# A change to a kernel

A Trainium2 kernel in raw Bass. Each change is traced through the code before it is run; then its result is given, and at the end why.

## The inputs

The reference program's inputs, by name, type and shape:

~~~text
x: float32 [2, 512, 128]
ctx_1024: float32 [2, 77, 128]
L0_xattn_W_q: float32 [128, 1024]
L0_xattn_W_kv: float32 [128, 2048]
L0_xattn_W_out: float32 [1024, 128]
L0_xattn_ln_gamma: float32 [128]
L0_xattn_ln_beta: float32 [128]
L0_ffn_Wg: float32 [128, 8]
L0_ffn_bg: float32 [8]
L0_ffn_W1: float32 [8, 128, 512]
L0_ffn_b1: float32 [8, 512]
L0_ffn_W3: float32 [8, 128, 512]
L0_ffn_b3: float32 [8, 512]
L0_ffn_W2: float32 [8, 512, 128]
L0_ffn_b2: float32 [8, 128]
~~~

## The kernel

This version passes the check below. Parts that the changes do not touch are left out, as marked.

~~~python
from contextlib import ExitStack
import concourse.bass as bass
from concourse import mybir
F32 = mybir.dt.float32
F32R = mybir.dt.float32r
ALU = mybir.AluOpType
ACT = mybir.ActivationFunctionType
AX = mybir.AxisListType
P = 128
BANK = 512
EPS = 1e-5
HALF_ROOT = -0.5
E_BASE = 2.718281828459045
def build(nc, x, ctx_in, w_q, w_kv, w_out, gamma, beta, w_g, b_g, w_1, b_1, w_3, b_3, w_2, b_2, out):
    B, S, D = x.shape
    M = ctx_in.shape[1]
    INNER = w_q.shape[1]
    DH = 64
    H = INNER // DH
    PAIRS = H // 2
    E = w_1.shape[0]
    FF = w_1.shape[2]
    FC = FF // P
    T = B * S // P
    TB = S // P
    HM = H * M
    CH = -(-HM // P)
    N = B * S
    SCALE = DH ** -0.5
    assert D == P and TB * P == BANK and E == 8
    ctx = ExitStack()
    with ctx:
        def sb(name, shape, dt=F32):
            return ctx.enter_context(nc.sbuf_tensor(name, shape, dt))
        def sem(name):
            return ctx.enter_context(nc.semaphore(name))
        psum = ctx.enter_context(nc.psum_tensor("psum", [P, 8, BANK], F32))
        ident = sb("ident", [P, P])
        neg_half = sb("neg_half", [P, T])
        euler = sb("euler", [P, TB, E])
        x_sb = sb("x_sb", [P, T, P])
# ... lines 42 to 44 left out
        wout_sb = sb("wout_sb", [P, PAIRS, P])
        wg_sb = sb("wg_sb", [P, E])
        bg_sb = sb("bg_sb", [P, E])
        VECS = 2 * E * FC + E + 2
# ... lines 49 to 57 left out
        vT = sb("vT", [P, PAIRS, B * M])
        g_hi = sb("g_hi", [P, B, HM], F32R)
        g_lo = sb("g_lo", [P, B, HM], F32R)
        voT = sb("voT", [P, B, HM])
        vo = sb("vo", [P, B, CH, P])
        stats = sb("stats", [P, T, 6])
        mv = sb("mv", [P, T, 2])
        rstd = sb("rstd", [P, T])
        xn = sb("xn", [P, T, P])
        xnT = sb("xnT", [P, T, P])
        xn_hi = sb("xn_hi", [P, T, P], F32R)
        xn_lo = sb("xn_lo", [P, T, P], F32R)
# ... lines 70 to 74 left out
        x2 = sb("x2", [P, T, P])
        xf = sb("xf", [P, T, P])
        xfT = sb("xfT", [P, N])
        xf_hi = sb("xf_hi", [P, N], F32R)
        xf_lo = sb("xf_lo", [P, N], F32R)
        lg = sb("lg", [P, TB, E])
# ... lines 81 to 89 left out
        combT = sb("combT", [E, N])
        comb_dram = nc.dram_tensor("comb_scratch", [E, N], F32, kind="Internal")
        cb = sb("cb", [P, E, N])
        b1_now = sb("b1_now", [P, FC])
        w_raw = sb("w_raw", [P, FC, 3, P])
        w_hi = sb("w_hi", [P, FC, 3, P], F32R)
        w_lo = sb("w_lo", [P, FC, 3, P], F32R)
        HB = 4
        old_prob = prob[:, :, :].rearrange("p n c -> p (n c)")
        silu, h, y_c = (old_prob[:, 2 * BANK * i:2 * BANK * (i + 1)].rearrange("p (n c) -> p n c", n=2) for i in range(3))
        h_hi, h_lo = (g[:, :, :].rearrange("p b c -> p (b c)")[:, 0:HB * BANK].rearrange("p (n c) -> p n c", n=HB)
                      for g in (g_hi, g_lo))
        acc = sb("acc", [P, 2, BANK])
        ld = {n: sem("ld_" + n) for n in ("x0", "x1", "ctx", "wq", "wk", "wv", "wout", "router", "vecs")}
        ident_ok = sem("ident_ok")
# ... lines 105 to 107 left out
        pre_act = sem("pre_act")
        pre_dve = sem("pre_dve")
        ln_stat = sem("ln_stat")
# ... lines 111 to 116 stand in the diff
        s_exp = sem("s_exp")
        s_rcp = sem("s_rcp")
        s_norm = sem("s_norm")
        st_mm = sem("st_mm")
        st_free = sem("st_free")
        x2_ok = sem("x2_ok")
        xf_hi_ok = sem("xf_hi_ok")
        xf_lo_ok = sem("xf_lo_ok")
        r_act = sem("r_act")
        r_exp1 = sem("r_exp1")
        r_dve = sem("r_dve")
        r_pr = sem("r_pr")
        comb_ok = sem("comb_ok")
        comb_st = sem("comb_st")
        cb_first = sem("cb_first")
        cb_ok = sem("cb_ok")
        raw_ok = [sem(f"raw_ok{c}") for c in range(FC)]
        hi_w = sem("hi_w")
        w_split = sem("w_split")
        b1_ok = sem("b1_ok")
        g1a = sem("g1a")
        g1b = sem("g1b")
        silu_ok = sem("silu_ok")
        gate_ok = sem("gate_ok")
        hhi_ok = sem("hhi_ok")
        hlo_ok = sem("hlo_ok")
# ... lines 143 to 148 stand in the diff
        stored = sem("stored")
# ... lines 150 to 159 stand in the diff
            plan += [("g", i)] + ([("xnT", i // 2)] if i % 2 and i // 2 < B else [])
        emptied_by = {"ctxT": "a", "vecs": "a", "wqT": "a", "kT": "a", "g": "ad", "xnT": "a"}
        PB = 8
        def empties(n, who):
# ... lines 164 to 186 stand in the diff
        block = ctx.enter_context(nc.Block())
        @block.sync
        def _(sp):
            x_v = x.rearrange("b (t p) d -> p (b t) d", p=P)
            sp.dma_start(x_sb[:, 0:TB, :], x_v[:, 0:TB, :]).then_inc(ld["x0"], 16)
# ... lines 192 to 197 left out
            sp.dma_start(wkv_sb[:, INNER:2 * INNER], w_kv[:, INNER:2 * INNER]).then_inc(ld["wv"], 16)
            sp.dma_start(wout_sb[:, :, :], w_out.rearrange("(c p) d -> p c d", p=P)).then_inc(ld["wout"], 16)
            sp.dma_start(wg_sb[:, :], w_g[:, :]).then_inc(ld["router"], 16)
            sp.dma_start(bg_sb[:, :], b_g.partition_broadcast(P)).then_inc(ld["router"], 16)
            def load_expert(e):
# ... lines 203 to 209 stand in the diff
            load_expert(0)
            load_expert(1)
            for b in range(B):
                half = slice(b * BANK, (b + 1) * BANK)
                sp.wait_ge(st_free, slot[("combT", b)] + 1)
                sp.dma_start(comb_dram[:, half], combT[:, half]).then_inc(comb_st, 16)
                sp.wait_ge(comb_st, 16 * (b + 1))
                for e in range(E):
                    sp.dma_start(cb[:, e, half], comb_dram[e:e + 1, half].partition_broadcast(P)).then_inc(cb_ok if e else cb_first, 16)
            with sp.Fori(2, E) as e:
                load_expert(e)
            out_v = out.rearrange("b (t p) d -> p (b t) d", p=P)
            for b in range(B):
                sp.wait_ge(o_ok, b + 1)
                sp.dma_start(out_v[:, b * TB:(b + 1) * TB, :], xn[:, b * TB:(b + 1) * TB, :]).then_inc(stored, 16)
            sp.wait_ge(stored, 16 * B)
        @block.gpsimd
        def _(pool):
            pool.memset(ident[:, :], 0.0).then_inc(ident_z, 1)
            pool.wait_ge(ident_z, 1)
            pool.affine_select(out=ident[:, :], in_=ident[:, :], compare_op=ALU.not_equal, fill=1.0,
                               base=0, pattern=[[-1, P]], channel_multiplier=1).then_inc(ident_ok, 1)
            pool.memset(neg_half[:, :], HALF_ROOT).then_inc(const_ok, 1)
            pool.memset(lower[:, :, :], 1.0).then_inc(const_ok, 1)
            pool.wait_ge(const_ok, 2)
            pool.affine_select(out=lower[:, :, :], in_=lower[:, :, :], compare_op=ALU.is_gt, fill=0.0,
# ... lines 236 to 255 stand in the diff
                pool.tensor_tensor(x2[:, t, :], x_sb[:, t, :], xf[:, t, :], ALU.add).then_inc(x2_ok, 1)
            for t in range(T):
# ... lines 258 to 284 stand in the diff
                    lo_part(e, c)
                accumulate(e - 1)
                for c in range(FC // 2):
                    lo_part(e + 1, c)
# ... lines 289 to 295 stand in the diff
            act.dma_start(x_sb[:, TB:T, :], x.rearrange("b (t p) d -> p (b t) d", p=P)[:, TB:T, :]).then_inc(ld["x1"], 16)
            act.dma_start(wq_sb[:, :], w_q[:, :]).then_inc(ld["wq"], 16)
            for n, (kind, i) in enumerate(plan):
                bank = psum[:, n % PB, :]
                act.wait_ge(pre_mm, n + 1)
                if kind == "ctxT":
                    ins = act.activation(ctxT[:, :], bank[:, 0:B * M], ACT.Copy)
# ... lines 303 to 306 left out
                elif kind == "kT":
                    g = kv_groups[i]
                    ins = act.activation(kT[:, g.start:g.stop, :],
                                         bank[:, 0:len(g) * B * M].rearrange("p (a m) -> p a m", a=len(g)), ACT.Copy)
                elif kind == "xnT":
                    if i == 0:
                        act.wait_ge(pre_act, place[("vecs", 0)] + 1)
                    for dst in (xn_hi, xnT):
                        ins = act.activation(dst[:, TB * i:TB * i + TB, :], bank.rearrange("p (a d) -> p a d", d=P),
# ... lines 316 to 333 stand in the diff
            def empty_xfT(b):
                half = slice(b * BANK, (b + 1) * BANK)
                act.wait_ge(st_mm, slot[("xfT", b)] + 1)
                act.activation(xf_hi[:, half], stage_bank(("xfT", b)), ACT.Copy).then_inc(xf_hi_ok, 1)
                act.activation(xfT[:, half], stage_bank(("xfT", b)), ACT.Copy).then_inc(st_free, 1)
            def exps(t):
                act.wait_ge(s_sub, t + 1)
                act.activation(prob[:, t % NP_, :], prob[:, t % NP_, :], ACT.Exp).then_inc(s_exp, 1)
            for i, g in enumerate(kv_groups):
                empty_stage(("vT", i), vT[:, g.start:g.stop, :],
                            stage_bank(("vT", i))[:, 0:len(g) * B * M].rearrange("p (a m) -> p a m", a=len(g)))
# ... lines 345 to 354 stand in the diff
                ins = act.activation(dst[:, full[0]:full[-1] + 1, :], src[:, 0:len(full), :], ACT.Copy)
                if len(full) < len(g):
                    c = g[-1]
                    ins = act.activation(dst[0:rows(c), c, :], src[0:rows(c), len(full), :], ACT.Copy)
                ins.then_inc(st_free, 1)
# ... lines 360 to 362 left out
            exps(2)
            for t in range(T):
                for i, g in enumerate(pt_groups):
                    act.wait_ge(st_mm, slot[("pT", t, i)] + 1)
# ... lines 367 to 391 stand in the diff
                    if j == 0:
# ... lines 393 to 416 stand in the diff
            hi_part(2 * FC * E - 1, (2 * FC - 1) % HB)
        @block.vector
        def _(dve):
            def copy_bank(n, kind, i):
                bank = psum[:, n % PB, :]
# ... lines 422 to 433 stand in the diff
                    stat[0] += 1
# ... lines 435 to 471 stand in the diff
                chain[0] += 1
                dve.wait_ge(s_dve, chain[0])
                dve.reciprocal(rowsum[:, t, :], rowsum[:, t, :]).then_inc(s_rcp, 1)
            for t in range(T):
                dve.wait_ge(s_mm, t + 1)
# ... lines 477 to 481 left out
                dve.tensor_tensor(heads(t), scores(t),
                                  negmax[:, t, :].rearrange("p (h o) -> p h o", o=1).broadcast_to([P, H, M]),
                                  ALU.add).then_inc(s_sub, 1)
                if t - LAG_T - 1 >= 0:
                    dve.wait_ge(x2_ok, t - LAG_T)
# ... lines 487 to 494 stand in the diff
            def link(ins):
                ins.then_inc(r_dve, 1)
# ... lines 497 to 500 left out
            def xf_lo_part(b):
                half = slice(b * BANK, (b + 1) * BANK)
                dve.wait_ge(xf_hi_ok, b + 1)
                dve.wait_ge(st_free, slot[("xfT", b)] + 1)
                dve.tensor_tensor(xf_lo[:, half], xfT[:, half], xf_hi[:, half].bitcast(F32), ALU.subtract).then_inc(xf_lo_ok, 1)
            def shift_logits(b):
                lgb = logit[b]
                dve.wait_ge(st_free, slot[("logits", b)] + 1)
                link(dve.tensor_tensor(lgb[:, :, :], lgb[:, :, :],
                                       bg_sb[:, :].rearrange("p (o e) -> p o e", o=1).broadcast_to([P, TB, E]), ALU.add))
                link(dve.tensor_reduce(red[:, :], lgb[:, :, :], AX.X, ALU.max))
                dve.tensor_tensor(expo[b][:, :, :], lgb[:, :, :], over_e(red[:, :]), ALU.subtract).then_inc(r_pr, 1)
            def rank_logits(b):
                lgb = logit[b]
                for t in range(TB):
                    other = lgb[:, t, :].rearrange("p (o e) -> p o e", o=1).broadcast_to([P, E, E])
                    me = lgb[:, t, :].rearrange("p (e o) -> p e o", o=1).broadcast_to([P, E, E])
                    dve.tensor_tensor(cmp_a[:, t * E:(t + 1) * E, :], other, me, ALU.is_gt).then_inc(r_dve, 1)
                    dve.tensor_tensor(cmp_b[:, t * E:(t + 1) * E, :], other, me, ALU.is_equal).then_inc(r_dve, 1)
                    route[0] += 2
                dve.wait_ge(r_dve, route[0])
                low4 = lower[:, :, :].rearrange("p e f -> p (e f)").rearrange("p (o n) -> p o n", o=1).broadcast_to([P, TB, E * E])
                b4 = cmp_b[:, :, :].rearrange("p (t e) f -> p t (e f)", t=TB)
                link(dve.tensor_tensor(b4, b4, low4, ALU.mult))
                link(dve.tensor_tensor(cmp_a[:, :, :], cmp_a[:, :, :], cmp_b[:, :, :], ALU.add))
                link(dve.tensor_reduce(rank[:, :, :].rearrange("p t e -> p (t e)"), cmp_a[:, :, :], AX.X, ALU.add))
                link(dve.tensor_scalar(rank[:, :, :], rank[:, :, :], 2.0, None, ALU.is_lt))
            def combine_weights(b):
                prb = expo[b]
                dve.wait_ge(r_exp1 if b else r_act, 1)
                link(dve.tensor_reduce(red[:, :], prb[:, :, :], AX.X, ALU.add))
                link(dve.reciprocal(red[:, :], red[:, :]))
                link(dve.tensor_tensor(prb[:, :, :], prb[:, :, :], over_e(red[:, :]), ALU.mult))
                link(dve.tensor_tensor(prb[:, :, :], prb[:, :, :], rank[:, :, :], ALU.mult))
                link(dve.tensor_reduce(red[:, :], prb[:, :, :], AX.X, ALU.add))
                link(dve.tensor_scalar(red[:, :], red[:, :], 1e-6, None, ALU.add))
                link(dve.reciprocal(red[:, :], red[:, :]))
                dve.tensor_tensor(comb[:, b * TB:(b + 1) * TB, :], prb[:, :, :], over_e(red[:, :]), ALU.mult).then_inc(comb_ok, 1)
# ... lines 539 to 560 stand in the diff
                                         op0=ALU.add, op1=ALU.mult).then_inc(y_used, 1)
            def gate(e, j, c):
                u = 2 * FC * e + j
                if not isinstance(u, int) or u >= 2:
                    dve.wait_ge(hlo_ok, u - 1)
                dve.wait_ge(g1b, u + 1)
                dve.wait_ge(silu_ok, u + 1)
                dve.scalar_tensor_tensor(out=h[:, j % 2, :], in0=psum[:, 2 + j % 2, :],
# ... lines 569 to 593 stand in the diff
                dve.tensor_tensor(xn[:, half, :], x2[:, half, :], psum[:, 6 + b, :].rearrange("p (t d) -> p t d", d=P),
                                  ALU.add).then_inc(o_ok, 1)
        @block.tensor
        def _(pe):
            def mm3(dst, w_h, w_l, m_h, m_l):
# ... lines 599 to 605 stand in the diff
                        if who in emptied_by[plan[n - PB][0]]:
                            pe.wait_ge(s, empties(n - PB, who))
                return psum[:, n % PB, :]
            def both_parities(banks, g, done, left, right):
# ... lines 610 to 619 stand in the diff
                    if i == 0:
                        pe.wait_ge(pre_act, empties(place[("wqT", PAIRS // 4 - 1)], "a"))
                    if par == 0:
                        both_parities([open_pre(n), open_pre(n + 1)], g, pre_mm, wqT, kT)
                    continue
                bank = open_pre(n)
# ... lines 626 to 642 left out
                else:
                    if i == 0:
                        pe.wait_ge(ld["wk"], 16)
                        pe.wait_ge(pre_act, 1)
                    for k, pair in enumerate(kv_groups[i]):
                        ins = pe.matmul(bank[:, k * B * M:(k + 1) * B * M], wkv_sb[:, pair * P:(pair + 1) * P],
                                        ctxT[:, :], start=True, stop=True)
                ins.then_inc(pre_mm, 1)
# ... lines 651 to 657 stand in the diff
                    cols = slice(k * BANK, min((k + 1) * BANK, HM))
                    ins = mm3(psum[:, 3 * (t % 2) + k, 0:cols.stop - cols.start], xn_hi[:, t, :], xn_lo[:, t, :],
                              g_hi[:, b, cols], g_lo[:, b, cols])
                ins.then_inc(s_mm, 1)
            def open_stage(key):
# ... lines 663 to 688 stand in the diff
                ins.then_inc(st_mm, 1)
            def router_mm(kind, b):
                bank = open_stage((kind, b))
                if kind == "xfT":
                    pe.wait_ge(ln_out, 2 * T + TB * (b + 1))
                elif kind == "logits":
                    pe.wait_ge(st_free, slot[("xfT", b)] + 1)
                else:
                    pe.wait_ge(comb_ok, b + 1)
                for k in range(TB):
                    t = TB * b + k
                    if kind == "xfT":
                        ins = pe.transpose(bank[:, k * P:(k + 1) * P], xf[:, t, :], ident[:, :])
                    elif kind == "logits":
                        ins = pe.matmul(bank[:, k * E:(k + 1) * E], xfT[:, t * P:(t + 1) * P], wg_sb[:, :],
                                        start=True, stop=True)
                    else:
# ... lines 706 to 720 stand in the diff
                        pe.wait_ge(st_free, slot[("pT", t, c // 4)] + 1)
# ... lines 722 to 766 stand in the diff
            for j in range(2 * FC):
                if j + LAG < 2 * FC:
# ... lines 769 to 775 stand in the diff
_INS = ['x', 'ctx_1024', 'L0_xattn_W_q', 'L0_xattn_W_kv', 'L0_xattn_W_out', 'L0_xattn_ln_gamma', 'L0_xattn_ln_beta',
        'L0_ffn_Wg', 'L0_ffn_bg', 'L0_ffn_W1', 'L0_ffn_b1', 'L0_ffn_W3', 'L0_ffn_b3', 'L0_ffn_W2', 'L0_ffn_b2']
# ... lines 778 to 796 left out
~~~

## The check

Each version is built for the chip and then run in the instruction-level simulator with its race detector on. The run must end, and the outputs must be finite and agree with the reference within bounds. A version can fail by a data race, a semaphore race, a deadlock, NaN or inf, wrong values, a read of memory that it has not written, or a refusal by the build. The simulator fills memory that was never written with NaN and refuses most reads of bytes that still belong to an earlier tile. The race detector takes semaphore waits and drains, with what follows from them, as order. Queue order serves between TensorE's matmuls and transposes, except in the row-tile case below; on another engine it does not order a compute instruction's write after an earlier compute instruction's read, whatever the distance. It also counts as data races, when nothing orders them, two engines on one PSUM bank and 32-partition quadrant, reads included; two matmuls from different row tiles of one tiling mode into one bank and quadrant; and two Pool instructions in which different Q7 cores both read or both write the same 16 partitions, the cores being counted from each operand's start partition. A wait on an engine's compute instruction covers its earlier compute instructions. Most reads of SBUF or PSUM bytes last written under another tensor's name are refused, padding included.

## Change 1, to the kernel above

~~~diff
--- before.py
+++ after.py
@@ -111,6 +111,7 @@
         ln_mv = sem("ln_mv")
         ln_pool = sem("ln_pool")
         ln_out = sem("ln_out")
+        xn_ok = [sem(f"xn_ok{b}") for b in range(B)]
         s_mm = sem("s_mm")
         s_dve = sem("s_dve")
         s_sub = sem("s_sub")
@@ -143,6 +144,7 @@
         g2_ok = sem("g2_ok")
         y_used = sem("y_used")
         acc_z = sem("acc_z")
+        acc_last = sem("acc_last")
         acc_ok = sem("acc_ok")
         o_mm = sem("o_mm")
         o_ok = sem("o_ok")
@@ -150,10 +152,10 @@
         PER = BANK // (B * M)
         kv_groups = [range(i, min(i + PER, PAIRS)) for i in range(0, PAIRS, PER)]
         h_groups = [(par, g) for g in kv_groups for par in range(2)]
-        def head_cols(a, b, par, g):
-            return a[:, b, :].rearrange("p (k two m) -> p two k m", two=2, m=M)[:, par, g.start:g.stop, :]
-        def bank_heads(bank, b, g):
-            return bank[:, 0:len(g) * B * M].rearrange("p (h b m) -> p h b m", b=B, m=M)[:, :, b, :]
+        def head_cols(a, par, g):
+            return a[:, :, (par * PAIRS + g.start) * M:(par * PAIRS + g.stop) * M]
+        def bank_heads(bank, g):
+            return bank[:, 0:len(g) * B * M].rearrange("p (b n) -> p b n", b=B)
         plan = [("ctxT", 0)] + [("kT", i) for i in range(len(kv_groups))] + [("wqT", i) for i in range(PAIRS // 4)]
         plan += [("vecs", 0)]
         for i in range(len(h_groups)):
@@ -164,23 +166,36 @@
             return sum(who in emptied_by[k] for k, _ in plan[:n + 1])
         place = {key: n for n, key in enumerate(plan)}
         assert len(h_groups) >= 2 * B
-        ROUTE_AT = {T - 3: "xfT", T - 2: "logits"}
-        FIRST_ORDER = [(0, 0), (1, 0), (2, 0), (0, 1), (1, 1), (2, 1), (3, 0), (3, 1)]
-        FIRST_DONE = [1 + max(j for j, (c, _) in enumerate(FIRST_ORDER) if c == k) for k in range(FC)]
+        WARM_UP = 16
         LAG_T = 3
         ORDER = [(j // 2, j % 2) for j in range(2 * FC)]
+        FIRST_ORDER = [(0, 0), (1, 0), (2, 0), (3, 0), (2, 1), (3, 1), (0, 1), (1, 1)]
+        LAST_ORDER = [(0, 0), (0, 1), (1, 0), (1, 1), (2, 0), (3, 0), (2, 1), (3, 1)]
+        assert FC == 4
+        FIRST_SPLIT = [2, 3, 0, 1]
+        def order_of(e):
+            return {0: FIRST_ORDER, E - 1: LAST_ORDER}.get(e, ORDER) if isinstance(e, int) else ORDER
+        def split_count(e, c):
+            return FIRST_SPLIT.index(c) + 1 if isinstance(e, int) and e == 0 else FC * e + (c + 1)
+        def split_in(parts, tokens_part, e, c):
+            if isinstance(e, int) and e == 0 and c < 2:
+                return tokens_part[:, 3 * c:3 * c + 3, :]
+            return parts[:, c, :, :]
+        halves = [range(0, TB), range(TB, T)]
+        norms = [halves[0], halves[1], halves[0], halves[1], halves[0], range(TB, T - 1), range(T - 1, T)]
+        normed_by = [sum(len(g) for g in norms[:n + 1]) for n in range(len(norms))]
         vo_groups = [(b, range(i, min(i + 4, CH))) for b in range(B) for i in range(0, CH, 4)]
         stage = [("vT", i) for i in range(len(kv_groups))] + [("voT", i) for i in range(len(h_groups))]
         stage += [("vo", i) for i in range(len(vo_groups))]
         pt_groups = [range(i, min(i + 4, CH)) for i in range(0, CH, 4)]
         for t in range(T):
-            stage += [("pT", t, i) for i in range(len(pt_groups))] + [("y", t)]
-            if t in ROUTE_AT:
-                stage += [(ROUTE_AT[t], 0)]
+            stage += [("pT", t, i) for i in range(len(pt_groups))] + ([("logits", 0)] if t == T - 2 else []) + [("y", t)]
+            if t == T - 3:
+                stage += [("xfT", 0)]
         stage += [("xfT", 1), ("logits", 1), ("combT", 0), ("combT", 1)]
         slot = {key: n for n, key in enumerate(stage)}
         def stage_bank(key):
-            return psum[:, 6 + slot[key] % 2, :]
+            return psum[:, 7 - slot[key] % 2, :]
         def rows(c):
             return min(P, HM - c * P)
         RANKED = 2 + 2 * TB
@@ -203,7 +218,7 @@
                 for c in range(FC):
                     cols = slice(c * P, (c + 1) * P)
                     if not isinstance(e, int) or e > 0:
-                        sp.wait_ge(w_split, FC * e + (c + 1 - FC))
+                        sp.wait_ge(w_split, split_count(e - 1, c))
                     sp.dma_start(w_raw[:, c, 0, :], w_1[bass.ds(e, 1), :, cols].rearrange("a k n -> (a k) n")).then_inc(raw_ok[c], 16)
                     sp.dma_start(w_raw[:, c, 1, :], w_3[bass.ds(e, 1), :, cols].rearrange("a k n -> (a k) n")).then_inc(raw_ok[c], 16)
                     sp.dma_start(w_raw[:, c, 2, :], w_2[bass.ds(e, 1), cols, :].rearrange("a k n -> (a k) n")).then_inc(raw_ok[c], 16)
@@ -236,20 +251,27 @@
                                base=0, pattern=[[1, E], [-1, E]], channel_multiplier=0).then_inc(const_ok, 1)
             pool.memset(euler[:, :, :], E_BASE).then_inc(const_ok, 1)
             pool.memset(acc[:, :, :], 0.0).then_inc(acc_z, 1)
-            groups = [0]
-            def rstd_step(tiles):
-                n = groups[0]
-                groups[0] += 1
-                pool.wait_ge(ln_mv, TB * (n + 1))
+            def norm(n, src, dst):
+                tiles = slice(norms[n].start, norms[n].stop)
+                pool.wait_ge(ln_mv, normed_by[n])
                 pool.tensor_scalar(rstd[:, tiles], mv[:, tiles, 1], EPS, None, ALU.add).then_inc(ln_pool, 1)
                 pool.wait_ge(ln_pool, 2 * n + 1)
                 pool.tensor_tensor(rstd[:, tiles], rstd[:, tiles], neg_half[:, tiles], ALU.pow).then_inc(ln_pool, 1)
-            first, second = slice(0, TB), slice(TB, T)
-            for tiles in (first, second, first, second):
-                rstd_step(tiles)
+                pool.wait_ge(ln_pool, 2 * n + 2)
+                for t in norms[n]:
+                    pool.tensor_scalar(dst[:, t, :], src[:, t, :], mv[:, t, 0:1], rstd[:, t:t + 1],
+                                       ALU.subtract, ALU.mult).then_inc(ln_out, 1)
+            norm(0, x_sb, xn)
+            norm(1, x_sb, xn)
+            norm(2, xn, xn)
+            norm(3, xn, xn)
+            second = slice(TB, T)
+            pool.wait_ge(pre_act, empties(place[("xnT", 1)], "a"))
+            pool.tensor_tensor(xn_lo[:, second, :], xnT[:, second, :], xn_hi[:, second, :].bitcast(F32),
+                               ALU.subtract).then_inc(xn_ok[1], 1)
             def lo_part(e, c):
-                pool.wait_ge(hi_w, FC * e + (c + 1))
-                pool.tensor_tensor(w_lo[:, c, :, :], w_raw[:, c, :, :], w_hi[:, c, :, :].bitcast(F32),
+                pool.wait_ge(hi_w, split_count(e, c))
+                pool.tensor_tensor(split_in(w_lo, xn_lo, e, c), w_raw[:, c, :, :], split_in(w_hi, xn_hi, e, c).bitcast(F32),
                                    ALU.subtract).then_inc(w_split, 1)
             def add_x(t):
                 pool.wait_ge(st_free, slot[("y", t)] + 1)
@@ -258,27 +280,32 @@
                 if t >= LAG_T:
                     add_x(t - LAG_T)
                 if t - LAG_T == TB - 1:
-                    rstd_step(first)
+                    norm(4, x2, xf)
+                if 4 <= t < 6:
+                    lo_part(0, FIRST_SPLIT[t - 4])
                 pool.wait_ge(s_rcp, t + 1)
                 pool.tensor_tensor(prob[:, t % NP_, :].rearrange("p (h m) -> p h m", h=H),
                                    prob[:, t % NP_, :].rearrange("p (h m) -> p h m", h=H),
                                    rowsum[:, t, :].rearrange("p (h o) -> p h o", o=1).broadcast_to([P, H, M]),
                                    ALU.mult).then_inc(s_norm, 1)
-                if LAG_T <= t < LAG_T + FC:
-                    lo_part(0, t - LAG_T)
-            for t in range(T - LAG_T, T):
+            lo_part(0, FIRST_SPLIT[2])
+            for t in range(T - LAG_T, T - 1):
                 add_x(t)
-            rstd_step(second)
+            lo_part(0, FIRST_SPLIT[3])
+            norm(5, x2, xf)
+            add_x(T - 1)
+            norm(6, x2, xf)
+            lo_part(1, 0)
             pool.wait_ge(r_pr, 2)
             pool.tensor_tensor(expo[1][:, :, :], euler[:, :, :], expo[1][:, :, :], ALU.pow).then_inc(r_exp1, 1)
             pool.wait_ge(acc_z, 1)
             pool.sem_inc(acc_ok, 2)
-            def accumulate(e):
-                for b in range(B):
+            def accumulate(e, halves=range(B)):
+                for b in halves:
                     pool.wait_ge(y_used, 2 * e + (b + 3))
                     pool.wait_ge(acc_ok, 2 * e + (b + 1))
                     pool.tensor_tensor(acc[:, b, :], acc[:, b, :], y_c[:, b, :], ALU.add).then_inc(acc_ok, 1)
-            for c in range(FC // 2):
+            for c in range(1, FC // 2):
                 lo_part(1, c)
             with pool.Fori(1, E - 1) as e:
                 for c in range(FC // 2, FC):
@@ -289,7 +316,7 @@
             for c in range(FC // 2, FC):
                 lo_part(E - 1, c)
             accumulate(E - 2)
-            accumulate(E - 1)
+            accumulate(E - 1, [0])
         @block.scalar
         def _(act):
             act.dma_start(ctx_sb[:, :, :], ctx_in.rearrange("b m d -> m b d")).then_inc(ld["ctx"], 16)
@@ -316,18 +343,18 @@
                                              ACT.Identity, scale=gamma_sb, bias=beta_sb)
                 else:
                     par, g = h_groups[i]
-                    for b in range(B):
-                        ins = act.activation(head_cols(g_hi, b, par, g), bank_heads(bank, b, g), ACT.Copy, scale=SCALE)
+                    ins = act.activation(head_cols(g_hi, par, g), bank_heads(bank, g), ACT.Copy, scale=SCALE)
                 ins.then_inc(pre_act, 1)
             def logits_of(b):
                 return stage_bank(("logits", b))[:, 0:TB * E].rearrange("p (t e) -> p t e", e=E)
-            def w_hi_part(e, c, past=None):
+            def w_hi_part(e, c):
                 act.wait_ge(raw_ok[c], 48 * e + 48)
-                if past is not None:
-                    act.wait_ge(g2_ok, HB + past)
-                elif not isinstance(e, int) or e > 0:
+                if isinstance(e, int) and e == 0:
+                    if c < 2:
+                        act.wait_ge(s_mm, T)
+                elif not isinstance(e, int) or e > 1 or c >= 2:
                     act.wait_ge(g2_ok, HB + 2 * FC * e + (2 * c + 2 - 2 * FC))
-                act.activation(w_hi[:, c, :, :], w_raw[:, c, :, :], ACT.Copy).then_inc(hi_w, 1)
+                act.activation(split_in(w_hi, xn_hi, e, c), w_raw[:, c, :, :], ACT.Copy).then_inc(hi_w, 1)
             def empty_stage(key, dst, src):
                 act.wait_ge(st_mm, slot[key] + 1)
                 act.activation(dst, src, ACT.Copy).then_inc(st_free, 1)
@@ -345,10 +372,9 @@
             exps(0)
             for i, (par, g) in enumerate(h_groups):
                 act.wait_ge(st_mm, slot[("voT", i)] + 1)
-                for b in range(B):
-                    ins = act.activation(head_cols(voT, b, par, g), bank_heads(stage_bank(("voT", i)), b, g), ACT.Copy)
-                ins.then_inc(st_free, 1)
-            exps(1)
+                act.activation(head_cols(voT, par, g), bank_heads(stage_bank(("voT", i)), g), ACT.Copy).then_inc(st_free, 1)
+                if i == 3:
+                    exps(1)
             def empty_chunks(key, g, dst):
                 full = [c for c in g if rows(c) == P]
                 src = stage_bank(key).rearrange("p (a d) -> p a d", d=P)
@@ -367,25 +393,26 @@
                     if i == 0 and t >= 2:
                         act.wait_ge(st_mm, slot[("y", t - 2)] + 1)
                     empty_chunks(("pT", t, i), g, probT[:, t % 2])
-                if t == T - 1:
+                if t == T - 2:
+                    empty_stage(("logits", 0), lg[:, :, :], logits_of(0))
+                if t < T - 1:
+                    empty_stage(("y", t), xf[:, t, :], stage_bank(("y", t))[:, 0:P])
+                if t + LAG_T < T:
+                    exps(t + LAG_T)
+                if t == T - 3:
+                    empty_xfT(0)
+                if t in (1, 2, 5, 6):
+                    w_hi_part(0, FIRST_SPLIT[{1: 0, 2: 1, 5: 2, 6: 3}[t]])
+                if t == T - 2:
                     act.wait_ge(r_pr, 1)
                     act.activation(pr[:, :, :], pr[:, :, :], ACT.Exp).then_inc(r_act, 1)
-                empty_stage(("y", t), xf[:, t, :], stage_bank(("y", t))[:, 0:P])
-                if t + LAG_T < T:
-                    exps(t + LAG_T)
-                if t < FC:
-                    w_hi_part(0, t)
-                if t in ROUTE_AT:
-                    if ROUTE_AT[t] == "logits":
-                        empty_stage(("logits", 0), lg[:, :, :], logits_of(0))
-                    else:
-                        empty_xfT(0)
-            act.preload_act_table(ACT.Silu)
+                    act.wait_ge(r_act, 1)
+                    act.preload_act_table(ACT.Silu)
             def experts(e, first, last):
                 if not first:
                     hi_part(2 * FC * e - 1, (2 * FC - 1) % HB)
                 act.activation(b1_now[:, :], b13T[:, 0, bass.ds(FC * e, FC)], ACT.Copy).then_inc(b1_ok, 1)
-                for j, (c, _) in enumerate(FIRST_ORDER if first else ORDER):
+                for j, (c, _) in enumerate(order_of(e)):
                     u = 2 * FC * e + j
                     act.wait_ge(g1a, u + 1)
                     act.wait_ge(gate_ok, u + 1)
@@ -393,24 +420,30 @@
                         act.wait_ge(b1_ok, e + 1)
                     act.activation(silu[:, j % 2, :], psum[:, j % 2, :], ACT.Silu,
                                    bias=b1_now[:, c:c + 1]).then_inc(silu_ok, 1)
+                    if first and j == 0:
+                        empty_stage(("y", T - 1), xf[:, T - 1, :], stage_bank(("y", T - 1))[:, 0:P])
+                    if first and j == 2:
+                        empty_xfT(1)
                     if j > 0:
                         hi_part(u - 1, (j - 1) % HB)
-                    if first and j == 1:
-                        empty_xfT(1)
-                    elif first and j == 2:
+                    if first and j == 3:
                         empty_stage(("logits", 1), logit[1][:, :, :], logits_of(1))
-                    elif first and j in (4, 6):
-                        b = (j - 4) // 2
-                        empty_stage(("combT", b), combT[:, b * BANK:(b + 1) * BANK], stage_bank(("combT", b))[0:E, :])
-                    if j in (1, 3) and not first:
+                    elif first and j == 6:
+                        empty_combT(0)
+                    if first and j in (3, 5):
+                        w_hi_part(1, j // 2 - 1)
+                    elif j in (1, 3) and not first:
                         w_hi_part(e, FC // 2 + j // 2)
-                    elif j in (5, 7) and not last:
-                        w_hi_part(e + 1, j // 2 - FC // 2, past=(FIRST_DONE[j // 2 - FC // 2] if first else None))
+                    elif j in (5, 7) and not first and not last:
+                        w_hi_part(e + 1, j // 2 - FC // 2)
+            def empty_combT(b):
+                empty_stage(("combT", b), combT[:, b * BANK:(b + 1) * BANK], stage_bank(("combT", b))[0:E, :])
             def hi_part(u, slot_h):
                 act.wait_ge(gate_ok, u + 3)
                 act.wait_ge(g2_ok, u + 1)
                 act.activation(h_hi[:, slot_h, :], h[:, slot_h % 2, :], ACT.Copy).then_inc(hhi_ok, 1)
             experts(0, True, False)
+            empty_combT(1)
             with act.Fori(1, E - 1) as e:
                 experts(e, False, False)
             experts(E - 1, False, True)
@@ -422,12 +455,10 @@
                 dve.wait_ge(pre_mm, n + 1)
                 par, g = h_groups[i]
                 dve.wait_ge(pre_act, empties(n, "a"))
-                for b in range(B):
-                    ins = dve.scalar_tensor_tensor(
-                        out=head_cols(g_lo, b, par, g), in0=bank_heads(bank, b, g), scalar=SCALE,
-                        in1=head_cols(g_hi, b, par, g).bitcast(F32), op0=ALU.mult, op1=ALU.subtract)
-                ins.then_inc(pre_dve, 1)
-            stat, normed = [0], [0]
+                dve.scalar_tensor_tensor(
+                    out=head_cols(g_lo, par, g), in0=bank_heads(bank, g), scalar=SCALE,
+                    in1=head_cols(g_hi, par, g).bitcast(F32), op0=ALU.mult, op1=ALU.subtract).then_inc(pre_dve, 1)
+            stat = [0]
             def ln_stats(src, tiles):
                 for t in tiles:
                     dve.bn_stats(stats[:, t, :], src[:, t, :]).then_inc(ln_stat, 1)
@@ -435,37 +466,26 @@
                 for k, t in enumerate(tiles):
                     dve.wait_ge(ln_stat, stat[0] - len(tiles) + k + 1)
                     dve.bn_aggr(mv[:, t, :], stats[:, t, :]).then_inc(ln_mv, 1)
-            def ln_apply(n, src, dst, tiles):
-                dve.wait_ge(ln_pool, 2 * n + 2)
-                for t in tiles:
-                    dve.tensor_scalar(dst[:, t, :], src[:, t, :], mv[:, t, 0:1], rstd[:, t:t + 1],
-                                      ALU.subtract, ALU.mult).then_inc(ln_out, 1)
-            first, second = range(0, TB), range(TB, T)
             dve.wait_ge(ld["x0"], 16)
-            ln_stats(x_sb, first)
+            ln_stats(x_sb, halves[0])
             dve.wait_ge(ld["x1"], 16)
-            ln_stats(x_sb, second)
-            ln_apply(0, x_sb, xn, first)
-            dve.wait_ge(ln_out, TB)
-            ln_stats(xn, first)
-            ln_apply(1, x_sb, xn, second)
-            dve.wait_ge(ln_out, 2 * TB)
-            ln_stats(xn, second)
-            ln_apply(2, xn, xn, first)
-            ln_apply(3, xn, xn, second)
+            ln_stats(x_sb, halves[1])
+            for b in range(B):
+                dve.wait_ge(ln_out, TB * (b + 1))
+                ln_stats(xn, halves[b])
             for n, (kind, i) in enumerate(plan):
                 if kind == "g":
                     copy_bank(n, kind, i)
-                elif kind == "xnT":
-                    half = slice(i * TB, (i + 1) * TB)
+                elif kind == "xnT" and i == 0:
+                    half = slice(0, TB)
                     dve.wait_ge(pre_act, empties(n, "a"))
                     dve.tensor_tensor(xn_lo[:, half, :], xnT[:, half, :], xn_hi[:, half, :].bitcast(F32),
-                                      ALU.subtract).then_inc(s_dve, 1)
+                                      ALU.subtract).then_inc(xn_ok[0], 1)
             def scores(t):
                 return psum[:, 3 * (t % 2):3 * (t % 2) + 3, :].rearrange("p a n -> p (a n)")[:, 0:HM].rearrange("p (h m) -> p h m", h=H)
             def heads(t):
                 return prob[:, t % NP_, :].rearrange("p (h m) -> p h m", h=H)
-            chain = [B]
+            chain = [0]
             def sums(t):
                 dve.wait_ge(s_exp, t + 1)
                 dve.tensor_reduce(rowsum[:, t, :], heads(t), AX.X, ALU.add).then_inc(s_dve, 1)
@@ -487,8 +507,10 @@
                     ln_stats(x2, [t - LAG_T - 1])
                 if t >= 1:
                     sums(t - 1)
-            ln_apply(4, x2, xf, first)
             sums(T - 1)
+            dve.wait_ge(s_sub, T)
+            dve.sem_inc(gate_ok, 2)
+            dve.sem_inc(y_used, 2)
             dve.wait_ge(ld["router"], 32)
             dve.wait_ge(const_ok, 4)
             route = [0]
@@ -539,22 +561,19 @@
             def late_stats(t):
                 dve.wait_ge(x2_ok, t + 1)
                 ln_stats(x2, [t])
+            shift_logits(0)
+            xf_lo_part(0)
             late_stats(T - 4)
-            xf_lo_part(0)
             late_stats(T - 3)
-            shift_logits(0)
             rank_logits(0)
             late_stats(T - 2)
             combine_weights(0)
-            late_stats(T - 1)
-            dve.sem_inc(gate_ok, 2)
-            dve.sem_inc(y_used, 2)
             def lo_part(u, j):
                 dve.wait_ge(hhi_ok, u + 1)
                 dve.tensor_tensor(h_lo[:, j % HB, :], h[:, j % 2, :], h_hi[:, j % HB, :].bitcast(F32),
                                   ALU.subtract).then_inc(hlo_ok, 1)
             def combine(e, b):
-                dve.wait_ge(g2_ok, 2 * FC * e + (HB + 2 * FC - 1 + b))
+                dve.wait_ge(g2_ok, 2 * FC * e + (HB + 1 + max(j for j, (_, half) in enumerate(order_of(e)) if half == b)))
                 dve.wait_ge(acc_ok, 2 * e + (b + 1))
                 dve.scalar_tensor_tensor(out=y_c[:, b, :], in0=psum[:, 4 + b, :], scalar=b2T[:, bass.ds(e, 1)],
                                          in1=cb[:, bass.ds(e, 1), b * BANK:(b + 1) * BANK].rearrange("p a n -> p (a n)"),
@@ -569,25 +588,29 @@
                                          scalar=b13T[:, 1, bass.ds(FC * e + c, 1)], in1=silu[:, j % 2, :],
                                          op0=ALU.add, op1=ALU.mult).then_inc(gate_ok, 1)
             def experts(e, first):
-                between = {0: lambda: ln_apply(5, x2, xf, second), 1: lambda: xf_lo_part(1), 2: lambda: shift_logits(1),
-                           3: lambda: rank_logits(1), 4: lambda: combine_weights(1)} if first else {}
-                for j, (c, _) in enumerate(FIRST_ORDER if first else ORDER):
+                between = {0: lambda: late_stats(T - 1), 2: lambda: xf_lo_part(1), 3: lambda: shift_logits(1),
+                           4: lambda: rank_logits(1), 7: lambda: combine_weights(1)} if first else {}
+                for j, (c, _) in enumerate(order_of(e)):
                     gate(e, j, c)
                     if j > 0 or not first:
                         lo_part(2 * FC * e + j - 1, (j - 1) % HB)
                     if j in between:
                         between[j]()
                     if 0 < j <= B and not first:
+                        if isinstance(e, int) and e == 1:
+                            dve.wait_ge(cb_first, 16 * j)
                         combine(e - 1, j - 1)
             experts(0, True)
-            dve.wait_ge(cb_first, 16 * B)
             experts(1, False)
             dve.wait_ge(cb_ok, 16 * (E - 1) * B)
-            with dve.Fori(2, E) as e:
+            with dve.Fori(2, E - 1) as e:
                 experts(e, False)
+            experts(E - 1, False)
             lo_part(2 * FC * E - 1, (2 * FC - 1) % HB)
             for b in range(B):
                 combine(E - 1, b)
+            dve.wait_ge(y_used, 2 * E + 2)
+            dve.tensor_tensor(acc[:, 1, :], acc[:, 1, :], y_c[:, 1, :], ALU.add).then_inc(acc_last, 1)
             for b in range(B):
                 dve.wait_ge(o_mm, b + 1)
                 half = slice(b * TB, (b + 1) * TB)
@@ -599,7 +622,6 @@
                 pe.matmul(dst, w_h, m_h, start=True, stop=False)
                 pe.matmul(dst, w_l, m_h, start=False, stop=False)
                 return pe.matmul(dst, w_h, m_l, start=False, stop=True)
-            pe.wait_ge(ident_ok, 1)
             def open_pre(n):
                 if n >= PB:
                     for who, s in (("a", pre_act), ("d", pre_dve)):
@@ -610,10 +632,14 @@
                 for k, pair in enumerate(g):
                     for par in range(2):
                         r = slice(DH * par, DH * par + DH)
-                        ins = pe.matmul(banks[par][:, k * B * M:(k + 1) * B * M], left[r, pair, :], right[r, pair, :],
+                        ins = pe.matmul(bank_heads(banks[par], g)[:, :, k * M:(k + 1) * M], left[r, pair, :],
+                                        right[r, pair, :].rearrange("p (b m) -> p b m", b=B),
                                         start=True, stop=True)
                         if k == len(g) - 1:
                             ins.then_inc(done, 1)
+            pe.wait_ge(ident_ok, 1)
+            for k in range(WARM_UP):
+                pe.transpose(psum[:, PB - 1, 0:P], ident[:, :], ident[:, :])
             for n, (kind, i) in enumerate(plan):
                 if kind == "g":
                     par, g = h_groups[i]
@@ -651,7 +677,7 @@
             def score_mm(t):
                 b = t // TB
                 if t % TB == 0:
-                    pe.wait_ge(s_dve, b + 1)
+                    pe.wait_ge(xn_ok[b], 1)
                 if t >= 2:
                     pe.wait_ge(s_sub, t - 1)
                 for k in range(3):
@@ -663,26 +689,33 @@
                 if slot[key] >= 2:
                     pe.wait_ge(st_free, slot[key] - 1)
                 return stage_bank(key)
-            pe.wait_ge(pre_act, empties(len(plan) - 1, "a"))
-            pe.wait_ge(pre_dve, empties(len(plan) - 1, "d"))
-            score_mm(0)
-            score_mm(1)
-            pe.wait_ge(ld["wv"], 16)
-            for i, g in enumerate(kv_groups):
+            def value_T(i):
                 bank = open_stage(("vT", i))
-                for k, pair in enumerate(g):
+                for k, pair in enumerate(kv_groups[i]):
                     ins = pe.matmul(bank[:, k * B * M:(k + 1) * B * M],
                                     wkv_sb[:, INNER + pair * P:INNER + (pair + 1) * P], ctxT[:, :], start=True, stop=True)
                 ins.then_inc(st_mm, 1)
+            def value_out(i):
+                pe.wait_ge(st_free, slot[("vT", i // 2)] + 1)
+                both_parities([open_stage(("voT", i)), open_stage(("voT", i + 1))], h_groups[i][1], st_mm, wout_sb, vT)
+            def emptied(n):
+                pe.wait_ge(pre_act, empties(n, "a"))
+                pe.wait_ge(pre_dve, empties(n, "d"))
+            pe.wait_ge(ld["wv"], 16)
+            emptied(max(n for n in range(len(plan)) if n % PB == 7))
+            value_T(0)
+            emptied(len(plan) - 1)
+            score_mm(0)
+            for i in range(1, len(kv_groups)):
+                value_T(i)
+            score_mm(1)
             pe.wait_ge(ld["wout"], 16)
-            for i, (par, g) in enumerate(h_groups):
-                if par == 0:
-                    pe.wait_ge(st_free, slot[("vT", i // 2)] + 1)
-                    both_parities([open_stage(("voT", i)), open_stage(("voT", i + 1))], g, st_mm, wout_sb, vT)
+            value_out(0)
             score_mm(2)
+            for i in range(2, len(h_groups), 2):
+                value_out(i)
+            pe.wait_ge(st_free, slot[("voT", len(h_groups) - 1)] + 1)
             for i, (b, g) in enumerate(vo_groups):
-                if i == 0:
-                    pe.wait_ge(st_free, slot[("voT", len(h_groups) - 1)] + 1)
                 bank = open_stage(("vo", i))
                 for k, c in enumerate(g):
                     ins = pe.transpose(bank[0:rows(c), k * P:(k + 1) * P], voT[:, b, c * P:c * P + rows(c)], ident[:, :])
@@ -706,15 +739,50 @@
                         ins = pe.transpose(bank[0:E, k * P:(k + 1) * P], comb[:, t, :], ident[:, :])
                 ins.then_inc(st_mm, 1)
             pe.wait_ge(ld["router"], 32)
+            LAG = 3
+            def up(e, j):
+                c, b = order_of(e)[j]
+                w_h, w_l = split_in(w_hi, xn_hi, e, c), split_in(w_lo, xn_lo, e, c)
+                u = 2 * FC * e + j
+                half = slice(b * BANK, (b + 1) * BANK)
+                pe.wait_ge(w_split, split_count(e, c))
+                pe.wait_ge(gate_ok, u + 1)
+                mm3(psum[:, j % 2, :], w_h[:, 0, :], w_l[:, 0, :], xf_hi[:, half], xf_lo[:, half]).then_inc(g1a, 1)
+                mm3(psum[:, 2 + j % 2, :], w_h[:, 1, :], w_l[:, 1, :], xf_hi[:, half], xf_lo[:, half]).then_inc(g1b, 1)
+            def down(e, j):
+                order = order_of(e)
+                c, b = order[j]
+                w_h, w_l = split_in(w_hi, xn_hi, e, c), split_in(w_lo, xn_lo, e, c)
+                mine = [k for k, (_, half) in enumerate(order) if half == b]
+                u = 2 * FC * e + j
+                pe.wait_ge(hlo_ok, u + 1)
+                if j == mine[0]:
+                    pe.wait_ge(y_used, 2 * e + (b + 1))
+                dst = psum[:, 4 + b, :]
+                pe.matmul(dst, w_h[:, 2, :], h_hi[:, j % HB, :], start=(j == mine[0]), stop=False)
+                pe.matmul(dst, w_l[:, 2, :], h_hi[:, j % HB, :], start=False, stop=False)
+                pe.matmul(dst, w_h[:, 2, :], h_lo[:, j % HB, :], start=False, stop=(j == mine[-1])).then_inc(g2_ok, 1)
+            def steady(e):
+                for j in range(2 * FC):
+                    k = j + LAG
+                    up(e + k // (2 * FC), k % (2 * FC)) if k >= 2 * FC else up(e, k)
+                    down(e, j)
+            pe.wait_ge(ld["router"], 32)
             for t in range(T):
                 pe.wait_ge(s_norm, t + 1)
                 for i, g in enumerate(pt_groups):
-                    if i == len(pt_groups) - 1 and t + LAG_T < T:
-                        score_mm(t + LAG_T)
+                    if i == len(pt_groups) - 1:
+                        if t + LAG_T < T:
+                            score_mm(t + LAG_T)
+                        elif t == T - 1:
+                            pe.wait_ge(xf_lo_ok, 1)
+                            up(0, 0)
                     bank = open_stage(("pT", t, i))
                     for k, c in enumerate(g):
                         ins = pe.transpose(bank[0:rows(c), k * P:(k + 1) * P], prob[:, t % NP_, c * P:c * P + rows(c)], ident[:, :])
                     ins.then_inc(st_mm, 1)
+                if t == T - 2:
+                    router_mm("logits", 0)
                 bank = open_stage(("y", t))
                 for c in range(CH):
                     if c % 4 == 0:
@@ -722,45 +790,21 @@
                     ins = pe.matmul(bank[:, 0:P], probT[0:rows(c), t % 2, c, :], vo[0:rows(c), t // TB, c, :],
                                     start=(c == 0), stop=(c == CH - 1))
                 ins.then_inc(st_mm, 1)
-                if t in ROUTE_AT:
-                    router_mm(ROUTE_AT[t], 0)
+                if t == T - 3:
+                    router_mm("xfT", 0)
             pe.sem_inc(g2_ok, HB)
-            LAG = 3
-            def up(e, j, order=ORDER):
-                c, b = order[j]
-                u = 2 * FC * e + j
-                half = slice(b * BANK, (b + 1) * BANK)
-                pe.wait_ge(w_split, FC * e + (c + 1))
-                pe.wait_ge(gate_ok, u + 1)
-                mm3(psum[:, j % 2, :], w_hi[:, c, 0, :], w_lo[:, c, 0, :], xf_hi[:, half], xf_lo[:, half]).then_inc(g1a, 1)
-                mm3(psum[:, 2 + j % 2, :], w_hi[:, c, 1, :], w_lo[:, c, 1, :], xf_hi[:, half], xf_lo[:, half]).then_inc(g1b, 1)
-            def down(e, j, order=ORDER):
-                c, b = order[j]
-                u = 2 * FC * e + j
-                pe.wait_ge(hlo_ok, u + 1)
-                if c == 0:
-                    pe.wait_ge(y_used, 2 * e + (b + 1))
-                dst = psum[:, 4 + b, :]
-                pe.matmul(dst, w_hi[:, c, 2, :], h_hi[:, j % HB, :], start=(c == 0), stop=False)
-                pe.matmul(dst, w_lo[:, c, 2, :], h_hi[:, j % HB, :], start=False, stop=False)
-                pe.matmul(dst, w_hi[:, c, 2, :], h_lo[:, j % HB, :], start=False, stop=(c == FC - 1)).then_inc(g2_ok, 1)
-            def steady(e):
-                for j in range(2 * FC):
-                    k = j + LAG
-                    up(e + k // (2 * FC), k % (2 * FC)) if k >= 2 * FC else up(e, k)
-                    down(e, j)
-            pe.wait_ge(xf_lo_ok, 1)
-            up(0, 0, FIRST_ORDER)
-            up(0, 1, FIRST_ORDER)
+            up(0, 1)
+            up(0, 2)
             router_mm("xfT", 1)
-            up(0, 2, FIRST_ORDER)
-            router_mm("logits", 1)
-            pe.wait_ge(xf_lo_ok, 2)
             for j in range(2 * FC):
                 k = j + LAG
-                up(1, k - 2 * FC) if k >= 2 * FC else up(0, k, FIRST_ORDER)
-                down(0, j, FIRST_ORDER)
-                if j in (1, 4):
+                if k == FC:
+                    pe.wait_ge(xf_lo_ok, 2)
+                up(1, k - 2 * FC) if k >= 2 * FC else up(0, k)
+                down(0, j)
+                if j == 0:
+                    router_mm("logits", 1)
+                elif j in (3, 5):
                     router_mm("combT", j // 4)
             with pe.Fori(1, E - 1) as e:
                 steady(e)
@@ -769,7 +813,7 @@
                     up(E - 1, j + LAG)
                 down(E - 1, j)
             for b in range(B):
-                pe.wait_ge(acc_ok, 2 * E + b + 1)
+                pe.wait_ge(*((acc_last, 1) if b else (acc_ok, 2 * E + 1)))
                 for k in range(TB):
                     ins = pe.transpose(psum[:, 6 + b, k * P:(k + 1) * P], acc[:, b, k * P:(k + 1) * P], ident[:, :])
                 ins.then_inc(o_mm, 1)
~~~

### Trace

1. The diff, in order.
   - New semaphores `xn_ok[b]` and `acc_last`.
   - `head_cols` becomes parity-major, and `bank_heads` batch-major.
   - New tables: `FIRST_ORDER`, `LAST_ORDER`, `FIRST_SPLIT`, `split_in` (w_hi/w_lo of expert 0, c<2, placed in xn_hi/xn_lo), `norms`. Stage order changes, and `stage_bank` becomes 7 minus parity.
   - Sync: loads wait on `split_count`.
   - Pool: takes over the layernorm application, the second half of xn_lo, and a new order of `lo_part`.
   - Act: new places for logits, xfT, w_hi and combT.
   - DVE: `gate_ok`/`y_used` seeds move, `combine` thresholds change, `cb_first` is waited per half, and the last acc add moves here.
   - PE: warm-up in bank 7, values interleaved with scores, `up(0, 0)` inside the t loop.
   TB=4, FC=4 and E=8; `acc` and the halves give B=2 and T=8.

2. Head layout. Do keys and values still pair up? g_hi, g_lo and voT all use `head_cols`, so column (par*PAIRS+k)*M is common to scores and vo. The bank layout (b, n) is written by `bank_heads(banks[par], g)[:, :, k * M:(k + 1) * M]` and read with the same split. The softmax works per M columns. This closes.

3. Warm-up and banks. The 16 transposes write bank 7 from `ident` after `ident_ok`. Plan entry 7 reuses bank 7 with later waits on `pre_act`, and Act had waited on later PE increments, so the reuse is ordered. vT 0 goes to bank 7 after `emptied(max(... n % PB == 7))`; scores and the other bank follow `emptied(len(plan) - 1)`. Each value pair keeps its two parities in two different banks.

4. Pool layernorm. `normed_by` is 4, 8, 12, 16, 20, 23, 24. Is rstd rewritten while an earlier Pool read is open? norm(2) waits `ln_mv` 12; DVE raises that only after `ln_out` 4, which covers norm(0). norm(3) goes through `ln_out` 8. norms 4 to 6 go through `x2_ok`, raised after those reads. mv and stats rewrites are covered by the same chains. PE's `ln_out` 20 for xfT 0 comes from norm(4) at Pool t=6, which needs DVE t=7's stats of tile 3; DVE t=7 needs score 7, issued at PE t=4. No cycle shows in the printed lines.

5. xn_hi as weights. c=0 and c=1 use tiles 0..2 and 3..5. Act waits `act.wait_ge(s_mm, T)` before writing, and that covers every score matmul; the subtractions that read xn_hi precede `xn_ok`, hence those matmuls. Act's order is c=2, 3, 0, 1, giving `hi_w` 1..4, and Pool's order is the same. `split_count(0, c)` is 3, 4, 1, 2, and the expert 1 load waits on those. For expert 1, w_hi c<2 is untouched by expert 0, so dropping that `g2_ok` wait is sound. c=2 and c=3 wait HB+6 and HB+8, past their last downs at positions 4 and 5.

6. `up(0, 0)` at t=7 writes banks 0 and 2 after `gate_ok` 1. DVE now adds that after `dve.wait_ge(s_sub, T)`, so all score reads are complete. `xf_lo_ok` 1 comes after `shift_logits(0)`, which needs logits 0 emptied at Act t=6. Act then waits `r_pr` 1, which is also from `shift_logits(0)`, so neither waits on the other. silu overlays old prob, but Act issues it after its waits on pT(7).

7. First expert. PE runs up 1, up 2, xfT 1, then j=0: up 3, down 0, logits 1. xfT 1 needs norm(6), hence tile 7's stats after gate 0, hence y(7) emptied at Act j=0. DVE emits gate 1 next, allowing up 3. Logits 1 needs Act j=2's empty. `xf_lo_ok` 2 comes at DVE j=2, before PE k=4. At PE j=5 combT 1 needs `comb_ok` 2, at DVE j=7. gate 7 needs up 7, issued at PE j=4, and `r_exp1` needs `r_pr` 2 from DVE j=3 and `lo_part(1, 0)` from Act j=3. The chain advances. Stage order on Act (y7, xfT1, logits1, combT0, combT1) matches the slots.

8. Late orders. In `LAST_ORDER` half 0 ends at position 5 and half 1 at 7; `combine` waits HB+6 and HB+8 on top of 2*FC*e. `steady(E-2)` issues the first three ups in `ORDER`, equal to the first three of `LAST_ORDER`. `acc_ok` ends at 2+15=17=2E+1, which PE waits for half 0. DVE's add to acc half 1 follows `combine(7, 1)`, which waited for `acc_ok` 16, and `y_used` 18. Closes.

9. cb for expert 0. Sync, for each b:
   `sp.wait_ge(st_free, slot[("combT", b)] + 1)`, the comb_dram store, `sp.wait_ge(comb_st, 16 * (b + 1))`, then the cb loads, with e=0 raising `cb_first` by 16.
   The old DVE code waited `dve.wait_ge(cb_first, 16 * B)`, that is 32, the full total. The new code in `experts(1, False)` has `dve.wait_ge(cb_first, 16 * j)`: 16 at j=1, 32 at j=2. Does 16 name the load for b=0 alone?

10. What separates the two loads? Between them Sync waits for combT 1 to be emptied and for the second `comb_st` store. Neither depends on the first cb load landing. Act empties combT 1 right after `experts(0, True, False)`, before expert 1, and DVE's j=1 wait does not gate Sync. So both `cb_first` loads can be in flight when DVE waits for 16. Being on one queue does not help: the Trainium skill's DMA page states that a DMA's 16 increments come from engines finishing independently, that completion is not FIFO per issuing engine, and that two in-flight DMAs on one semaphore can fill a lower threshold before the first has landed.

11. Can another wait cover it? Before `combine(0, 0)`, DVE waits on `g2_ok`, `acc_ok` and compute semaphores; none comes from the cb loads. `cb_ok` is awaited only after `experts(1, False)`. The value 16 can thus be met by a mix of increments, and cb[:, 0, 0:512] may be read early. Other shared DMA semaphores are safe, among them these: `ld["router"]` is waited at its total 32, `comb_st` is waited before the next store, and the next expert's `raw_ok` loads wait on `w_split`.

12. Forecast. No deadlock, shape or alias fault was found in the printed lines. The one fault is the threshold 16 on `cb_first` with a second unordered DMA increment on it, a race in the semaphore itself, with the read of cb as its consequence. A semaphore race is the expected first report; a residual chance remains that the checker takes same-queue DMA increments as ordered.

Verdict before the run: it fails with a semaphore race (chance of passing: 21 in 100).

### Result

The version failed with a semaphore race.

~~~text
SemaphoreRace: SP (I-105) increments semaphore 138:cb_first from 16 to 32 and is not ordered after DVE (I-1095)'s wait for it >= 16, which can be met by SP (I-94) (incremented it to 16) and also by this update: on hardware the wait may pass after either.
~~~

## Trying a fix

Steps 9 to 11 found this fault. `SP (I-94)` is the half 0 load that takes `cb_first` to 16, `SP (I-105)` the half 1 load that takes it to 32, and `DVE (I-1095)` the new `dve.wait_ge(cb_first, 16 * j)` at j=1. Each half needs its own semaphore.

~~~diff
--- before.py
+++ after.py
@@ -130,5 +130,5 @@
         comb_ok = sem("comb_ok")
         comb_st = sem("comb_st")
-        cb_first = sem("cb_first")
+        cb_first = [sem(f"cb_first{b}") for b in range(B)]
         cb_ok = sem("cb_ok")
         raw_ok = [sem(f"raw_ok{c}") for c in range(FC)]
@@ -231,5 +231,5 @@
                 sp.wait_ge(comb_st, 16 * (b + 1))
                 for e in range(E):
-                    sp.dma_start(cb[:, e, half], comb_dram[e:e + 1, half].partition_broadcast(P)).then_inc(cb_ok if e else cb_first, 16)
+                    sp.dma_start(cb[:, e, half], comb_dram[e:e + 1, half].partition_broadcast(P)).then_inc(cb_ok if e else cb_first[b], 16)
             with sp.Fori(2, E) as e:
                 load_expert(e)
@@ -599,5 +599,5 @@
                     if 0 < j <= B and not first:
                         if isinstance(e, int) and e == 1:
-                            dve.wait_ge(cb_first, 16 * j)
+                            dve.wait_ge(cb_first[j - 1], 16)
                         combine(e - 1, j - 1)
             experts(0, True)
~~~

Each `cb_first[b]` receives exactly one DMA's 16, so the wait at j names the load of half j - 1, which `combine(0, j - 1)` reads, and no second increment can meet it. `cb_ok` is still awaited only at its total of 224. One more semaphore is used, with ample room likely. No new wait cycle arises, since DVE's two waits stand where they stood and ask for the same two loads. The main risk is a second fault in the large reordering that this report hid. Chance of passing: 77 in 100.

The patched version passed the check.

The pass confirms that one semaphore per half ends the report and that no further fault was hidden behind it, in the simulator; the patched version was not run on a chip. The patch cures the fault and gives up no overlap. "Each half needs its own semaphore" is too strong: a Sync wait for `cb_first` at 16 before the second load would also order it.

## Why change 1 failed

An increment that a wait did not count is safe when it is ordered after the wait, or after the increments that the wait counted. Before the change, `dve.wait_ge(cb_first, 16 * B)` asked for the full total, so no increment was left over.

The rule comes from the message and the Trainium skill's DMA page. By that page a chip is exposed too: `combine(0, 0)` could read `cb` before all of half 0 has landed. Not run on a chip.

The trace in hindsight. The forecast was right. Steps 9 to 11 decided it: the lowered threshold, the independence of the second load from the wait, and the absence of another covering wait.

The pass of the patched version settles, for the simulator, the doubts of steps 2 to 8 on deadlock, aliasing and bank reuse. Step 4's "in the printed lines" and step 6's silu overlay on `prob` leaned partly on left-out lines.

To carry over. When one wait for the total of a semaphore shared by several DMAs is split into waits for partial counts, check that each later DMA's issue is ordered after the earlier wait or after the increments which that wait counts; otherwise add such an order, keep the wait for the total, or give the DMAs that may be in flight together separate semaphores.
